# A change to a kernel

A Trainium2 kernel in raw Bass. Each change is traced through the code before it is run; then its result is given, and at the end why.

## The inputs

From the reference program:

~~~python
kernel_name = 'mk_flamingo_gated_d2_seqx_r8_d89b05'
~~~

The reference program's inputs, by name, type and shape:

~~~text
x: float32 [16, 64, 256]
ctx_2048: float32 [16, 64, 256]
mask_BxS2_ik0: int32 [16, 64]
g_xattn: float32 [2]
g_ffn: float32 [2]
L0_xattn_Wq: float32 [256, 256]
L0_xattn_bq: float32 [256]
L0_xattn_Wk: float32 [256, 256]
L0_xattn_bk: float32 [256]
L0_xattn_Wv: float32 [256, 256]
L0_xattn_bv: float32 [256]
L0_xattn_Wo: float32 [256, 256]
L0_xattn_bo: float32 [256]
L0_xattn_ln_gamma: float32 [256]
L0_xattn_ln_beta: float32 [256]
L0_xattn_residual_scale: float32 []
L0_ffn_rw1: float32 [256, 128]
L0_ffn_rw2: float32 [128, 8]
L0_ffn_w1: float32 [8, 256, 1024]
L0_ffn_b1: float32 [8, 1024]
L0_ffn_w2: float32 [8, 1024, 256]
L0_ffn_b2: float32 [8, 256]
L1_ffn_gate_weight: float32 [64, 256]
L1_ffn_inv_mapping: int32 [8, 8]
L1_ffn_mask_up_W: float32 [8, 256, 8]
L1_ffn_gate_W: float32 [8, 176, 256]
L1_ffn_gate_qa: float32 [8, 8, 8, 256]
L1_ffn_gate_qb: float32 [8, 8, 176, 8]
L1_ffn_gate_scale: float32 [8, 176]
L1_ffn_up_W: float32 [8, 176, 256]
L1_ffn_up_qa: float32 [8, 8, 8, 256]
L1_ffn_up_qb: float32 [8, 8, 176, 8]
L1_ffn_up_scale: float32 [8, 176]
L1_ffn_down_W: float32 [8, 256, 176]
L1_ffn_down_qa: float32 [8, 8, 8, 176]
L1_ffn_down_qb: float32 [8, 8, 256, 8]
L1_ffn_down_scale: float32 [8, 256]
L1_ffn_sh_gate_W: float32 [352, 256]
L1_ffn_sh_up_W: float32 [352, 256]
L1_ffn_sh_down_W: float32 [256, 352]
~~~

## The kernel

This version passes the check below. Parts that the changes do not touch are left out, as marked.

~~~python
from contextlib import ExitStack
import concourse.bass as bass
from concourse import mybir
ALU = mybir.AluOpType
ACT = mybir.ActivationFunctionType
AX = mybir.AxisListType
F32 = mybir.dt.float32
F32R = mybir.dt.float32r
I32 = mybir.dt.int32
ds = bass.ds
P = 128
B, S, D = 16, 64, 256
# ... lines 13 to 19 left out
E0, I0 = 8, 1024
C0 = I0 // P
E1, G1, K1, R1 = 64, 8, 8, 8
# ... lines 23 to 30 left out
KR = K1 * R1
CH = 512
NCH = T // CH
TC = CH // P
# ... lines 35 to 41 left out
WX, WL, WD, WA, WN = 0, 1024, 1408, 1920, 2176
# ... lines 43 to 45 left out
MS = 3 * K1
# ... lines 47 to 53 left out
    def __init__(self, engine, sem, base=0):
        self.engine, self.sem, self.base, self.n = engine, sem, base, 0
# ... lines 56 to 68 left out
def build(nc, x_in, ctxT_in, ctxTt_in, ctx2_in, mask_in, gx_in, gf_in, wq_in, wk_in, wv_in, wo_in, bqk_in,
          rows_in, rs_in, rw1_in, rw2_in, w1_in, b1_in, w2_in, b2_in, gw_in, inv_in, mu_in, wf_in, sc_in,
          ws_in, out):
    with ExitStack() as ctx:
        psum = [ctx.enter_context(nc.psum_tensor(f"bank{i}", [P, 512], F32)) for i in range(8)]
        def buf(name, shape, dt=F32, where=ctx):
            return where.enter_context(nc.sbuf_tensor(name, shape, dt))
        def sem(name):
            return ctx.enter_context(nc.semaphore(name))
        x = buf("x", [P, NT, D])
        ident = buf("ident", [P, P])
# ... lines 80 to 102 left out
        ce_done, ce_copied, nh_ready = sem("ce_done"), sem("ce_copied"), sem("nh_ready")
        nmr_ready = sem("nmr_ready")
        ce_in = [sem(f"ce_in{j}") for j in range(CB)]
        runs_ready, rank_done, pos_ready = sem("runs_ready"), sem("rank_done"), sem("pos_ready")
        dve_steps, pool_steps = Steps(nc.vector, sem("dve_step")), Steps(nc.gpsimd, sem("pool_step"))
        turns = sem("turns")
        xg = nc.dram_tensor("moe_rows", (NSLOT * ST, XW), F32).ap()
        xacc = nc.dram_tensor("moe_sum", (T + ST, D), F32).ap()
        xg_zero, routing_ready = sem("xg_zero"), sem("routing_ready")
        y_added = sem("y_added")
# ... lines 113 to 118 stand in the diff
                nc.gpsimd.tensor_tensor(kx[:, j, k, :, :], rows(keys, mask.shape[1]), each(mask, S), ALU.mult
                                        ).then_inc(kx_ready, 1)
        def over_tiles(engine, step, unrolled=False):
            def body(it, last):
                for s in range(XR):
                    after = [(XR * it + s + d, (s + d) % XR) for d in range(3)]
                    step(*(None if last and s + d >= XR else after[d] for d in range(3)))
            if unrolled:
                for it in range(NT // XR - 1):
                    body(it, False)
# ... lines 129 to 132 left out
        class Norm:
            var_ready, rstd_ready = sem("norm_var_ready"), sem("norm_rstd_ready")
            rows_ready, turned = sem("norm_rows_ready"), sem("norm_turned")
            def __init__(self, hn, norms, turns):
                self.hn, self.halves, self.tiles = hn, 2 * norms, NT * turns
# ... lines 138 to 140 left out
            def statistics(self, dve, v, scale2=None, src=None, before=None, stats_done=False):
                src = x if src is None else src
                for half in range(2):
                    tiles = slice(half * NT // 2, (half + 1) * NT // 2)
                    if before is not None:
# ... lines 146 to 152 left out
                    if scale2 is None:
                        nc.vector.tensor_scalar(var[:, tiles], mv[:, tiles, 1], EPS, None, ALU.add
                                                ).then_inc(self.var_ready, 1)
                    else:
                        nc.vector.tensor_scalar(var[:, tiles], mv[:, tiles, 1], scale2, EPS, ALU.mult,
                                                ALU.add).then_inc(self.var_ready, 1)
            def power(self, pool):
                for half in range(2):
                    tiles = slice(half * NT // 2, (half + 1) * NT // 2)
                    pool.wait_ge(self.var_ready, self.halves + half + 1)
                    nc.gpsimd.tensor_tensor(rstd[:, tiles], var[:, tiles], mhalf[:, tiles], ALU.pow
                                            ).then_inc(self.rstd_ready, 1)
            def normalise(self, dve, src=None):
                src = x if src is None else src
                for t in range(NT):
                    if t % (NT // 2) == 0:
                        dve.wait_ge(self.rstd_ready, self.halves + t // (NT // 2) + 1)
                    nc.vector.tensor_scalar(self.hn[:, t, :], src[:, t, :], mv[:, t, 0:1], rstd[:, t:t + 1],
                                            ALU.subtract, ALU.mult).then_inc(self.rows_ready, 1)
            def transpose(self, pe):
                for t in range(NT):
                    pe.wait_ge(self.rows_ready, self.tiles + t + 1)
                    for k in range(KT):
                        at = k * 2 * P + (t % 2) * P
                        last = nc.tensor.transpose(psum[t // 2][:, at:at + P], self.hn[:, t, k * P:(k + 1) * P],
                                                   ident[:, :])
# ... lines 179 to 222 left out
        with ExitStack() as s1:
# ... lines 224 to 261 left out
            with ExitStack() as s1a:
# ... lines 263 to 272 left out
                with nc.Block() as block:
# ... lines 274 to 295 left out
                    def _(pool):
# ... lines 297 to 305 left out
                        g(nc.gpsimd.memset(ident[:, :], 0.0))
                        g(nc.gpsimd.memset(hmask[:, :], 1.0))
                        g.wait()
                        nc.gpsimd.affine_select(out=ident[:, :], in_=ident[:, :], compare_op=ALU.not_equal, fill=1.0,
# ... lines 310 to 332 left out
                    def _(dve):
# ... lines 334 to 353 left out
                        v(nc.vector.tensor_scalar(ones_r[:, :], ident[:, :], 0.0, 1.0, ALU.mult, ALU.add))
# ... lines 355 to 357 left out
                        v(nc.vector.tensor_scalar(bpart[:, 1, :], brow[:, :].bitcast(F32), ident[:, 0:1], None,
                                                  ALU.mult))
                        v.wait()
                        for j in range(1, 3):
# ... lines 362 to 367 left out
                            v(nc.vector.scalar_tensor_tensor(to, brow[:, :].bitcast(F32), ident[:, j:j + 1],
# ... lines 369 to 371 left out
                    def _(pe):
                        pe.wait_ge(const_ready, 1)
                        pe.wait_ge(ld_x[0], 16)
                        for _ in range(6):
                            nc.tensor.matmul(psum[0][:, :], ident[:, :], x[:, 0:2, :].rearrange("p t d -> p (t d)"),
# ... lines 377 to 399 left out
                    def _(act):
# ... lines 401 to 425 left out
                        for j in range(4):
                            nc.scalar.activation(hT[:, :, 2 * P * j:2 * P * (j + 1)], n1.turned_bank(act, j),
                                                 ACT.Copy).then_inc(h_ready, 1)
# ... lines 429 to 434 left out
            with ExitStack() as s2:
# ... lines 436 to 442 left out
                o_turned, o_copied = sem2("o_turned"), sem2("o_copied")
                NI = B // XC
                with nc.Block() as block:
# ... lines 446 to 467 left out
                    def _(pe):
                        pe.sem_inc(v_done, XR)
                        pe.sem_inc(s_done, XC)
                        def values(tile):
                            n, s = tile
                            pe.wait_ge(o_copied, n + 1)
# ... lines 474 to 504 left out
                                    if hp == HP - 1:
                                        last.then_inc(pv_done, 1)
                        def turn(tile):
                            n, s = tile
                            pe.wait_ge(o_ready, n + 1 + XR)
                            for k in range(KT):
                                last = nc.tensor.transpose(psum[s][:, k * P:(k + 1) * P],
                                                           o[:, s, k * HT:(k + 1) * HT, :].rearrange(
                                                               "p h d -> p (h d)"), ident[:, :])
                            last.then_inc(o_turned, 1)
                        def step(tile, nxt, _):
# ... lines 516 to 521 stand in the diff
                                for e in range(2):
                                    const_row(pe, w2c, e)
                            pe.wait_ge(vx_ready, 4 * (tile[0] + 1))
                            turn(tile)
                        scores((0, 0))
                        values((0, 0))
                        over_tiles(pe, step, unrolled=True)
                    @block.vector
                    def _(dve):
                        dve.sem_inc(sc_ready, NR * XR)
                        dve.sem_inc(o_ready, XR)
# ... lines 533 to 564 left out
                        def step(tile, nxt, _):
                            if nxt is not None:
                                clip(nxt)
                            divide(tile)
                            if nxt is not None:
                                values(nxt)
# ... lines 571 to 574 left out
                    def _(act):
# ... lines 576 to 579 left out
                        act.sem_inc(o_copied, XR)
# ... lines 581 to 589 left out
                        def step(tile, nxt, _):
                            if nxt is not None:
                                exponentials(nxt)
# ... lines 593 to 595 left out
                            nc.scalar.activation(oT[:, :, ds(n * P, P)],
                                                 psum[s][:, 0:KT * P].rearrange("p (k t) -> p k t", k=KT),
                                                 ACT.Copy).then_inc(o_copied, 1)
                        exponentials((0, 0))
                        over_tiles(act, step)
            with ExitStack() as s3:
# ... lines 602 to 609 left out
                nd, n2 = Norm(dl, 1, 1), Norm(hn, 2, 1)
                w2c.append(hT[:, :, :].rearrange("p k t -> p (k t)"))
                hT_ready, r1_done, rg_ready, lg_done = sem("h3_ready"), sem("r1_done"), sem("rg_ready"), sem("lg_done")
                with nc.Block() as block:
# ... lines 614 to 620 left out
                    def _(pool):
# ... lines 622 to 656 left out
                                                pattern=[[-1, E0], [1, E0]], channel_multiplier=0).then_inc(const3, 1)
                        nd.power(pool)
                        n2.power(pool)
                    @block.tensor
                    def _(pe):
                        for j in range(NT // 2):
                            nc.tensor.matmul(psum[j][:, :], ones_r[:, :], rows(brow[:, :], 2), start=True, stop=False)
                        for t in range(NT):
                            for k in range(KT):
                                last = nc.tensor.matmul(psum[t // 2][:, (t % 2) * D:(t % 2 + 1) * D],
# ... lines 667 to 675 stand in the diff
                            if c == 1:
                                pe.wait_ge(ce_copied, CG)
                            for k in range(KT):
                                last = nc.tensor.matmul(psum[4 + c][:, :], rw1[:, k, :], hT[:, k, c * CH:(c + 1) * CH],
                                                        start=(k == 0), stop=(k == KT - 1))
                            last.then_inc(r1_done, 1)
                        for t in range(NT):
                            if t % TC == 0:
                                pe.wait_ge(rg_ready, t // TC + 1)
                            last = nc.tensor.matmul(psum[6][:, t * E0:(t + 1) * E0], rg[:, t * P:(t + 1) * P],
# ... lines 686 to 688 left out
                    def _(dve):
# ... lines 690 to 699 left out
                        dve.wait_ge(nd.rstd_ready, nd.halves + 2)
# ... lines 701 to 707 left out
                        n2.statistics(dve, v, before=onto_stream)
                        dve.wait_ge(n2.rstd_ready, n2.halves + 1)
                        nc.vector.scalar_tensor_tensor(nmr[:, :], mv[:, 0:NT // 2, 0], -1.0, rstd[:, 0:NT // 2],
                                                       ALU.mult, ALU.mult).then_inc(nmr_ready, 1)
                        dve.wait_ge(n2.rstd_ready, n2.halves + 2)
                        dve.wait_ge(n2.rows_ready, n2.tiles + NT // 2)
                        for t in range(NT // 2, NT):
                            nc.vector.tensor_scalar(hn[:, t, :], x[:, t, :], mv[:, t, 0:1], rstd[:, t:t + 1],
                                                    ALU.subtract, ALU.mult).then_inc(n2.rows_ready, 1)
# ... lines 717 to 719 left out
                    def _(act):
                        act.wait_ge(ce_done, E0)
                        for j in range(CG):
                            own = slice(32 * j, 32 * j + E0)
                            nc.scalar.activation(cst[own, :], psum[5][own, 0:D], ACT.Copy).then_inc(ce_copied, 1)
                        act.wait_ge(nmr_ready, 1)
                        for t in range(NT // 2):
                            nc.scalar.activation(hn[:, t, :], x[:, t, :], ACT.Identity, bias=nmr[:, t:t + 1],
                                                 scale=rstd[:, t:t + 1]).then_inc(n2.rows_ready, 1)
                        for j in range(4):
                            cols = slice(2 * P * j, 2 * P * (j + 1))
                            nc.scalar.activation(hT[:, :, cols], n2.turned_bank(act, j), ACT.Copy
                                                 ).then_inc(hT_ready, 1)
                        act.wait_ge(n2.rows_ready, n2.tiles + NT)
                        nc.scalar.activation(nh[:, :, :], hn, ACT.Copy).then_inc(nh_ready, 1)
# ... lines 735 to 752 left out
        n5 = Norm(rawb[:, 0:2048].rearrange("p (t d) -> p t d", t=NT), 3, 2)
        with ExitStack() as s4:
# ... lines 755 to 773 left out
            def halves(ap, h):
# ... lines 775 to 785 left out
            with nc.Block() as block:
                @block.sync
                def _(sp):
                    for done in tile_sems:
                        sp.sem_clear(done)
                    def weights(i):
# ... lines 792 to 798 left out
                        else:
                            sp.dma_start(halves(raw1[s], 0), w1[:, :, 0:CH]).then_inc(w1_in_sem[s], 16)
                            sp.dma_start(halves(raw1[s], 1), w1[:, :, CH:2 * CH]).then_inc(w1b_in, 16)
# ... lines 802 to 816 left out
                    sp.wait_ge(routing_ready, 1)
# ... lines 818 to 839 left out
                def _(pool):
# ... lines 841 to 851 left out
                    pool.wait_ge(pos_ready, 1)
# ... lines 853 to 877 left out
                    n5.power(pool)
                @block.tensor
                def _(pe):
                    for _ in range(7):
                        nc.tensor.matmul(psum[0][:, 0:D], ident[:, :], x[:, 0, :], start=True, stop=True)
                    pe.wait_ge(const3, 14)
                    pe.wait_ge(runs_ready, 1)
                    nc.tensor.matmul(psum[4][:, 0:(NT + 1) * E0], ones[:, :],
                                     runs[:, 3, 3:4 + NT, :].rearrange("p t e -> p (t e)"), start=True, stop=False)
                    nc.tensor.matmul(psum[4][:, 0:NT * E0], lower[:, :],
                                     runs[:, 0, 4:4 + NT, :].rearrange("p t e -> p (t e)"), start=False, stop=True
                                     ).then_inc(rank_done, 1)
# ... lines 890 to 895 stand in the diff
                                pe.wait_ge(take_ready, 2 * i + t // TC + 1)
                                for n, part in enumerate((nl, nh)):
                                    last = nc.tensor.matmul(turn_bank(i)[:, k * ST:(k + 1) * ST],
                                                            part[:, t, k * P:(k + 1) * P], take[i][:, t, :],
                                                            start=(t == 0 and n == 0), stop=(t == NT - 1 and n == 1))
                        last.then_inc(x_turned, 1)
                    def turn(i):
                        pe.wait_ge(xs_in[i % 4], 16 * (i // 4 + 1))
                        pe.wait_ge(xlo_ready, i - 1)
                        for t in range(tiles_of(i)):
                            for k in range(KT):
                                at = k * ST + t * P
                                last = nc.tensor.transpose(turn_bank(i)[:, at:at + P],
                                                           xs[:, i % 4, t, k * P:(k + 1) * P], ident[:, :])
# ... lines 910 to 960 left out
                    for t in range(NT):
                        last = nc.tensor.transpose(psum[6 + t // TC][:, (t % TC) * P:(t % TC + 1) * P],
                                                   wts[:, t, :], ident[:, :])
# ... lines 964 to 973 left out
                    pe.wait_ge(ylo_ready, 1)
                    for t in range(NT):
                        last_product(0, t, first=(t % 2 == 0))
                    output(NSLOT - 1)
                    for t in range(NT):
                        if t % TC == 0:
                            pe.wait_ge(w_copied, 1 + t // TC)
                        nc.tensor.matmul(psum[t // 2][:, (t % 2) * D:(t % 2 + 1) * D], watT[:, t * P:(t + 1) * P],
                                         cst[:, :], start=False, stop=False)
                        if t % 2 == 1:
# ... lines 984 to 989 stand in the diff
                    act.wait_ge(lm_ready, 1)
                    nc.scalar.activation(lg[:, :, :], lg[:, :, :], ACT.Exp).then_inc(ex_ready, 1)
                    nc.scalar.activation(hx[:, 1, :, 0:D], hn, ACT.Copy).then_inc(copied, 1)
                    nc.scalar.preload_act_table(ACT.Gelu)
                    def w2_hi(i):
                        s = i % 2
                        act.wait_ge(w2_in_sem[s], 16 * (i // 2 + 1))
                        if i >= 2:
                            act.wait_ge(y_done, i - 1)
                        nc.scalar.activation(whi[:, s, W2], raw2[s], ACT.Copy).then_inc(w2_high, 1)
                    def x_hi(i):
# ... lines 1001 to 1004 left out
                        if i < NB:
                            nc.scalar.activation(xhi[:, s, :, :].rearrange("p k t -> p (k t)"), turn_bank(i)[:, :],
                                                 ACT.Copy).then_inc(xhi_ready, 1)
                        else:
                            nc.scalar.activation(xhi[:, s, :, 0:P], by_k(turn_bank(i)[:, :])[:, :, 0:P], ACT.Copy
                                                 ).then_inc(xhi_ready, 1)
                    def gelu(i):
# ... lines 1012 to 1015 left out
                        for b in range(4):
# ... lines 1017 to 1024 left out
                            if i < NB:
                                nc.scalar.activation(hhi[:, s, 2 * b:2 * b + 2, :].rearrange("p m t -> p (m t)"),
                                                     ga[:, b, :], ACT.Copy).then_inc(hi_ready, 1)
                            else:
                                nc.scalar.activation(hhi[:, s, 2 * b:2 * b + 2, 0:P], by_k(ga[:, b, :])[:, :, 0:P],
                                                     ACT.Copy).then_inc(hi_ready, 1)
                    def y_out(i):
# ... lines 1032 to 1036 left out
                        for t in range(tiles_of(i)):
                            nc.scalar.activation(yb[:, s, t, :], y_bank(i)[:, t * D:(t + 1) * D], ACT.Copy,
                                                 scale=xs[:, i % 4, t, D + 1:D + 2]).then_inc(y_ready, 1)
                    x_hi(0)
                    for i in range(NSLOT):
# ... lines 1042 to 1047 left out
                        if i == 3:
                            nc.scalar.activation(ident_r[:, :], ident[:, :], ACT.Copy)
                            nc.scalar.activation(far_r[:, :], far[:, :], ACT.Copy)
                    def y_high(i):
                        act.wait_ge(y_done, i + 1)
                        nc.scalar.activation(xhi[:, i % 2, :, P:2 * P], by_k(y_bank(i)[:, 0:D]), ACT.Copy,
                                             scale=xs[:, i % 4, 0, D + 1:D + 2]).then_inc(yhi_ready, 1)
                    y_high(NSLOT - 2)
                    for c in range(NCH):
                        act.wait_ge(w_turned, c + 1)
                        act.wait_ge(w2_low, NSLOT)
                        nc.scalar.activation(watT[:, c * CH:(c + 1) * CH], psum[6 + c][:, :], ACT.Copy
                                             ).then_inc(w_copied, 1)
                    def shared_high(h):
                        act.wait_ge(ws_loaded, 16 * NS)
                        nc.scalar.activation(whi[:, h, WN:WN + SN], raw[:, h * SN:(h + 1) * SN], ACT.Copy
# ... lines 1064 to 1068 left out
                    for t in range(NT // 2):
                        nc.scalar.activation(n5.hn[:, t, :], x[:, t, :], ACT.Identity, bias=nmr[:, t:t + 1],
                                             scale=rstd[:, t:t + 1]).then_inc(n5.rows_ready, 1)
                    for j in range(4):
                        nc.scalar.activation(qT[:, :, 2 * P * j:2 * P * (j + 1)], n5.turned_bank(act, j), ACT.Copy,
                                             scale=QSCALE)
                @block.vector
                def _(dve):
# ... lines 1077 to 1107 left out
                    def position():
# ... lines 1109 to 1153 left out
                        nc.vector.tensor_scalar(expert[:, :], whose[:, :], float(1 - E0), None, ALU.add
                                                ).then_inc(routing_ready, 1)
# ... lines 1156 to 1162 left out
                        nc.vector.tensor_copy(pos[:, :, :].rearrange("p k t -> p (k t)"), posf[:, :]
                                              ).then_inc(pos_ready, 1)
# ... lines 1165 to 1197 left out
                    def first_split(h):
                        dve.wait_ge(w1b_in if h else w1_in_sem[0], 16)
                        nc.vector.tensor_copy(halves(whi[:, 0, W1], h), halves(raw1[0], h)).then_inc(w1_high, 1)
                        dve.wait_ge(w1_high, h + 1)
                        nc.vector.tensor_tensor(halves(wlo[:, 0, W1], h), halves(raw1[0], h),
                                                halves(whi[:, 0, W1], h).bitcast(F32), ALU.subtract
# ... lines 1204 to 1305 left out
                    n5.statistics(dve, v, before=add)
                    dve.wait_ge(n5.rstd_ready, n5.halves + 1)
                    nc.vector.scalar_tensor_tensor(nmr[:, :], mv[:, 0:NT // 2, 0], -1.0, rstd[:, 0:NT // 2],
                                                   ALU.mult, ALU.mult).then_inc(nmr5_ready, 1)
                    dve.wait_ge(n5.rstd_ready, n5.halves + 2)
                    dve.wait_ge(n5.rows_ready, n5.tiles + NT // 2)
                    for t in range(NT // 2, NT):
                        nc.vector.tensor_scalar(n5.hn[:, t, :], x[:, t, :], mv[:, t, 0:1], rstd[:, t:t + 1],
                                                ALU.subtract, ALU.mult).then_inc(n5.rows_ready, 1)
                    shared_low(0)
        sems2.close()
        with ExitStack() as s5:
            with ExitStack() as s6:
# ... lines 1319 to 1334 left out
                with nc.Block() as block:
# ... lines 1336 to 1356 left out
                    def _(pe):
# ... lines 1358 to 1364 left out
                            pe.wait_ge(s_read, KT * n + k + 1)
                            nc.tensor.matmul(psum[KT * s + k][:, :], ident_r[:, :], rows(far_r[:, :], HT),
                                             start=True, stop=False)
                            for h in range(2):
                                last = nc.tensor.matmul(psum[KT * s + k][h * S:(h + 1) * S, :],
                                                        qs[:, 2 * s + h, k, :],
                                                        kx[s][:, h, k, :, :].rearrange("p h s -> p (h s)"),
                                                        start=False, stop=True)
                            last.then_inc(s_done, 1)
                        def step(tile, nxt, _):
# ... lines 1375 to 1380 stand in the diff
                                for q in range(HP // KT):
                                    last = nc.tensor.transpose(psum[4 + k][:, q * P:(q + 1) * P],
                                                               sm[:, s, k, 2 * q:2 * q + 2, :].rearrange(
                                                                   "p h s -> p (h s)"), ident[:, :])
                                last.then_inc(p_turned, 1)
                            for k in range(1, KT):
                                if nxt is not None:
                                    scores(nxt, k)
                            pe.wait_ge(pt_ready, KT * (n + 1) + KT)
                            pe.wait_ge(o_added, n + 1)
                            pe.wait_ge(vx_ready, 2 * (2 * n + 2) + 2 * XC)
                            for hp in range(HP):
                                for h in range(2):
                                    last = nc.tensor.matmul(
                                        psum[6 + s][h * S:(h + 1) * S, hp * 2 * VC:(hp + 1) * 2 * VC],
                                        pt[:, s, hp, h * S:(h + 1) * S], vx[:, 2 * s + h, hp, :],
                                        start=True, stop=True)
                                    if hp == HP - 1:
# ... lines 1399 to 1405 stand in the diff
                        dve.sem_inc(o_added, XR)
                        def masked(tile):
                            n, s = tile
                            v = Steps(dve, mask_step, n * 2 * KT)
                            dve.wait_ge(p_turned, KT * (n + 1))
                            for k in range(KT):
                                dve.wait_ge(s_done, 2 * n + k + 1 + XC)
                                bank = psum[KT * s + k][:, :].rearrange("p (h s) -> p h s", s=S)
                                part = sm[:, s, k, :, :]
                                nc.vector.tensor_tensor(part, bank, rows(lo_b[:, :], HT), ALU.max
# ... lines 1416 to 1420 left out
                        def step(tile, nxt, _):
                            if nxt is not None:
                                masked(nxt)
# ... lines 1424 to 1439 left out
                    def _(act):
# ... lines 1441 to 1444 left out
                        def queries(tile):
                            n, s = tile
                            for h in range(2):
# ... lines 1448 to 1450 left out
                                nc.scalar.activation(qs[:, j, :, :], qT[:, :, ds((2 * n + h) * S, S)], ACT.Copy
# ... lines 1452 to 1471 left out
                        def step(tile, nxt, after):
                            n, s = tile
                            for k in range(KT):
# ... lines 1475 to 1477 left out
                                nc.scalar.activation(pt[:, s, k * 4:k * 4 + 4, :].rearrange("p q t -> p (q t)"),
                                                     psum[4 + k][:, :], ACT.Copy).then_inc(pt_ready, 1)
                            if after is not None:
                                queries(after)
                                values(after)
                            if nxt is not None:
                                exponentials(nxt)
# ... lines 1485 to 1496 left out
        with ExitStack() as s7:
# ... lines 1498 to 1500 left out
            wT = buf("wT", [4 * K1, G1, T], F32R, s7)
            scal = buf("scal", [P, NT, G1], F32, s7)
            selw = buf("selw", [4 * K1, P], F32R, s7)
            s1c = buf("s1c", [4 * K1, 2], F32, s7)
# ... lines 1505 to 1549 left out
            def high_part(s, part):
                a, b = WPARTS[part]
                nc.scalar.activation(whi[:, s, a:b], raw[:, a:b], ACT.Copy).then_inc(wh_ready, 1)
            with ExitStack() as s7a:
# ... lines 1554 to 1568 left out
                jk = buf("jk", [4 * K1, P], F32, s7a)
                pi = buf("pi", [4 * K1, 4], I32, s7a)
                pf = buf("pf", [4 * K1, 3], F32, s7a)
                n7 = Norm(hn, 4, 3)
# ... lines 1573 to 1579 left out
                with nc.Block() as block:
# ... lines 1581 to 1586 left out
                    def _(pool):
                        g = pool_steps
                        exact = dict(allow_small_or_imprecise_dtypes=True)
                        g(nc.gpsimd.iota(eidx[:, :], pattern=[[0, 1]], base=0, channel_multiplier=1, **exact))
                        g(nc.gpsimd.iota(pi[:, 0:1], pattern=[[0, 1]], base=0, channel_multiplier=1))
                        g(nc.gpsimd.iota(jk[:, :], pattern=[[0, 2], [1, K1], [0, R1]], base=0, channel_multiplier=0,
                                         **exact))
                        g.wait()
                        g(nc.gpsimd.memset(pre[:, :, E1:], 2.0))
                        g(nc.gpsimd.memset(wst[:, :, :, 3 * K1:4 * K1].bitcast(F32), 0.0))
                        g.wait()
                        pool.sem_inc(iota_ready, 1)
# ... lines 1599 to 1604 stand in the diff
                            if t % 2 == 0:
                                pe.wait_ge(hT_ready, t // 2 + 1)
                            for k in range(KT):
                                last = nc.tensor.matmul(psum[0][:, t * E1:(t + 1) * E1], hT[:, k, t * P:(t + 1) * P],
                                                        gw[:, k, :], start=(k == 0), stop=(k == KT - 1))
                        last.then_inc(g_done, 1)
                    @block.vector
                    def _(dve):
                        v = v7
                        n7.statistics(dve, v)
                        n7.normalise(dve)
# ... lines 1616 to 1639 left out
                                                    ALU.subtract).then_inc(nlo_ready, 1)
                    @block.scalar
                    def _(act):
                        for j in range(4):
                            nc.scalar.activation(hT[:, :, 2 * P * j:2 * P * (j + 1)], n7.turned_bank(act, j),
                                                 ACT.Copy).then_inc(hT_ready, 1)
                        act.wait_ge(hT_ready, 4)
                        for k in range(KT):
                            nc.scalar.activation(nhi[:, k, :], hT[:, k, :], ACT.Copy).then_inc(nhi_ready, 1)
                s_t, s_sg, s_hf, s_hi = sem("s_t_done"), sem("s_sg_ready"), sem("s_hf_ready"), sem("s_hi_ready")
# ... lines 1650 to 1655 stand in the diff
                ITEMS = NS * NCH
                UNITS = (P, IB)
                S_BANKS = (3, 7, 1, 2)
                ST_BANKS = (0, 4, 5, 6)
                with nc.Block() as block:
                    @block.sync
                    def _(sp):
                        sp.wait_ge(prep_ready, 1)
                        load_group(sp, 1)
                    @block.gpsimd
# ... lines 1666 to 1673 left out
                    def _(pe):
# ... lines 1675 to 1691 left out
                        def down(q):
                            h = q // NCH
                            pe.wait_ge(s_lo, 2 * q + 2)
                            for t in range(TC):
                                if q:
                                    pe.wait_ge(s_acc, TC * (q - 1) + t + 1)
                                tok = slice(t * P, (t + 1) * P)
                                ops = []
                                for m, r in enumerate(UNITS):
                                    at = WN + SD + m * D
                                    ops += [(a[0:r, q % 2, m, tok], w[0:r, h, at:at + D])
# ... lines 1703 to 1713 stand in the diff
                                last = nc.tensor.matmul(psum[7 * c][:, t * E1:(t + 1) * E1],
                                                        wdT[:, at:at + P], sel[:, :], start=True, stop=True)
                            last.then_inc(f_done, 1)
                        hidden(0)
                        by_place(0)
                        by_place(1)
                        hidden(1)
                        pe.wait_ge(z_ready, 2)
# ... lines 1722 to 1727 stand in the diff
                        pe.wait_ge(s_hf, 2 * ITEMS)
                        for q in range(2):
                            for c in range(NCH):
                                for t in range(TC):
                                    last = nc.tensor.transpose(psum[ST_BANKS[q * NCH + c]][:, t * P:(t + 1) * P],
                                                               wst[:, c * TC + t, 4 * q:4 * q + 4, :].bitcast(F32
# ... lines 1734 to 1739 stand in the diff
                        def split(q):
                            if q > 1:
                                dve.wait_ge(s_dn, TC * (q - 1))
                            for m, r in enumerate(UNITS):
                                dve.wait_ge(s_t, 3 * q + 2 + m)
                                dve.wait_ge(s_sg, 2 * q + m + 1)
                                if q:
                                    dve.wait_ge(s_lo, 2 * q)
                                up = psum[5 + m][m * UB:m * UB + r, :]
                                nc.vector.tensor_tensor(hf[0:r, m, :], sg[0:r, m, :], up, ALU.mult
# ... lines 1750 to 1765 left out
                        halves = [slice(c * TC, (c + 1) * TC) for c in range(NCH)]
                        for h in halves:
# ... lines 1768 to 1771 left out
                        for c, h in enumerate(halves):
# ... lines 1773 to 1788 left out
                        def views(h):
                            flat, z = big[:, 0, h, :], big[:, 1, h, :]
                            f3, z3 = (a.rearrange("p t (g k) -> p t g k", k=K1) for a in (flat, z))
                            return flat, z, f3, z3, z.rearrange("p t (g k) -> p (t g) k", k=K1)
                        for c, h in enumerate(halves):
# ... lines 1794 to 1806 left out
                            nc.vector.tensor_tensor(zg, zg, each(tg8[:, 1, h, :].rearrange("p t g -> p (t g)"), K1),
# ... lines 1808 to 1810 left out
                        for c, h in enumerate(halves):
# ... lines 1812 to 1817 left out
                            v(nc.vector.tensor_tensor(zg, zg, each(tg8[:, 0, h, :].rearrange("p t g -> p (t g)"), K1),
                                                      ALU.mult))
                            v.wait()
                            nc.vector.tensor_copy(wst[:, h, :, 0:K1], z3).then_inc(hi_ready, 1)
                            dve.wait_ge(hi_ready, c + 1)
                            nc.vector.tensor_tensor(wst[:, h, :, 2 * K1:3 * K1], z3,
                                                    wst[:, h, :, 0:K1].bitcast(F32), ALU.subtract
# ... lines 1825 to 1830 left out
                        for g in range(4):
                            nc.vector.tensor_copy(wT[:, g, CH:2 * CH],
                                                  psum[ST_BANKS[1]][g * 4 * K1:(g + 1) * 4 * K1, :])
                        accumulate(3)
                    @block.scalar
                    def _(act):
# ... lines 1837 to 1843 left out
                        def high(q):
                            for m, r in enumerate(UNITS):
                                act.wait_ge(s_hf, 2 * q + m + 1)
                                nc.scalar.activation(hhi[0:r, q % 2, m, :], hf[0:r, m, :], ACT.Copy
                                                     ).then_inc(s_hi, 1)
                        halves = [slice(c * TC, (c + 1) * TC) for c in range(NCH)]
                        for c, h in enumerate(halves):
# ... lines 1851 to 1853 left out
                        for c in range(NCH):
                            act.wait_ge(wd_turned, c + 1)
                            nc.scalar.activation(wdT[:, c * CH:(c + 1) * CH], psum[1 + c][0:E1, :], ACT.Copy
# ... lines 1857 to 1859 left out
                        for c, h in enumerate(halves):
# ... lines 1861 to 1864 left out
                        high_part(0, 0)
                        high_part(0, 1)
                        for c, h in enumerate(halves):
                            act.wait_ge(hi_ready, c + 1)
                            nc.scalar.activation(wst[:, h, :, K1:2 * K1], wst[:, h, :, 0:K1].bitcast(F32), ACT.Copy
                                                 ).then_inc(st_ready, 1)
                        silu(2)
                        high(2)
                        silu(3)
                        high(3)
                        for n in (0, 2, 3):
# ... lines 1876 to 1882 stand in the diff
                xlo = buf("xlo", [P, NCH, KT, CH], F32R, s8)
                we = buf("we", [P, NCH, CH], F32, s8)
                spare = raw[:, WN:WN + 3 * CH].rearrange("p (j c) -> p j c", j=3)
                waf = spare[:, 0, :]
                wahi = buf("wahi", [P, CH], F32R, s8)
                walo = buf("walo", [P, CH], F32R, s8)
                sg0 = spare[:, 1, :]
                sg1 = buf("sg1", [IB, CH], F32, s8)
                h0f = spare[:, 2, :]
                h1f = buf("h1f", [P, CH], F32, s8)
                h0hi = buf("h0hi", [P, NCH, CH], F32R, s8)
# ... lines 1894 to 1923 left out
                with nc.Block() as block:
# ... lines 1925 to 1952 left out
                    def _(pe):
# ... lines 1954 to 1975 left out
                        def body(prev, i, nxt):
                            if i is not None:
# ... lines 1978 to 1980 left out
                            if i is not None:
# ... lines 1982 to 1991 left out
                            if nxt is not None:
                                mixed(nxt)
                            if i is not None:
# ... lines 1995 to 1998 left out
                            if prev is not None:
                                wait(pe, "hlo_ready", 2 * prev["n"] + 2)
                                if i is None:
# ... lines 2002 to 2006 left out
                            if i is not None:
                                stream(i, 2, src)
                            if i is not None:
# ... lines 2010 to 2019 left out
                            if prev is not None:
# ... lines 2021 to 2029 left out
                                output(0, 0)
                                if i is not None:
                                    wait(pe, "we_ready", n + 1)
                                wait(pe, "acc_ready", TC * (m - 1) + 2)
                                output(1, 0)
                                wait(pe, "wadlo_ready", m + 1)
                                for t in range(TC):
                                    if t >= 2:
                                        wait(pe, "acc_ready", TC * (m - 1) + t + 1)
                                        if t == 2 and nxt is not None:
# ... lines 2040 to 2046 stand in the diff
                        def mix(i):
                            n = i["n"]
                            for k in range(KT):
                                wait(dve, "mu_done", KT * n + k + 1)
                                wait(dve, "xhi_ready", KT * (n - 1) + k + 1)
                                wait(dve, "xlo_ready", KT * (n - 1) + k + 1)
                                nc.vector.tensor_tensor(xef[:, k, :], psum[k][:, :], hT[:, k, cols(i)], ALU.add
                                                        ).then_inc(q8["xef_ready"], 1)
                            for k in range(KT):
                                wait(dve, "xhi_ready", KT * n + k + 1)
# ... lines 2057 to 2068 left out
                        def body(prev, i, nxt):
                            if i is not None:
# ... lines 2071 to 2078 left out
                            if nxt is not None:
                                mix(nxt)
                            if prev is not None:
# ... lines 2082 to 2089 left out
                            if i is not None:
# ... lines 2091 to 2097 left out
                            if prev is not None:
                                accumulate(prev, [0])
                            if i is not None:
# ... lines 2101 to 2104 left out
                            if prev is not None:
                                accumulate(prev, range(1, TC))
                            if i is not None:
# ... lines 2108 to 2118 left out
                    def _(act):
                        def mix(i):
                            for k in range(KT):
                                wait(act, "xef_ready", KT * i["n"] + k + 1)
                                nc.scalar.activation(xhi[:, i["c"], k, :], xef[:, k, :], ACT.Copy
# ... lines 2124 to 2134 left out
                        def body(prev, i, nxt):
                            if i is not None:
# ... lines 2137 to 2139 left out
                                nc.scalar.activation(we[:, c, :], psum[3][:, :], ACT.Copy).then_inc(q8["we_ready"], 1)
                                wait(act, "waf_ready", n + 1)
                                nc.scalar.activation(wahi[:, :], waf, ACT.Copy).then_inc(q8["wahi_ready"], 1)
                            if i is not None and i["c"] == 1:
                                high(i, 1)
                            if nxt is not None:
                                mix(nxt)
                            if prev is not None:
                                m, cp = prev["n"], prev["c"]
                                wait(act, "wadf_ready", m + 1)
                                nc.scalar.activation(h1hi[UB:P, cp, :], h1f[UB:P, :], ACT.Copy
                                                     ).then_inc(q8["wadhi_ready"], 1)
                            if i is not None:
# ... lines 2153 to 2159 left out
                                nc.scalar.activation(h0hi[:, c, :], h0f, ACT.Copy).then_inc(q8["hhi_ready"], 1)
                                wait(act, "hf_ready", 2 * n + 2)
                                nc.scalar.activation(h1hi[0:IB, c, :], h1f[0:IB, :], ACT.Copy
# ... lines 2163 to 2201 left out
        n, _, c = a.shape
# ... lines 2203 to 2243 left out
~~~

## The check

Each version is built for the chip and then run in the instruction-level simulator with its race detector on. The run must end, and the outputs must be finite and agree with the reference within bounds. A version can fail by a data race, a semaphore race, a deadlock, NaN or inf, wrong values, a read of memory that it has not written, or a refusal by the build. The simulator fills memory that was never written with NaN and refuses most reads of bytes that still belong to an earlier tile.

## Change 1, to the kernel above

~~~diff
--- before.py
+++ after.py
@@ -113,6 +113,9 @@
         ws_loaded, ws_ready, wsh_ready = sem("ws_loaded"), sem("ws_ready"), sem("wsh_ready")
         wts_ready, w_turned, w_copied, add_done = sem("wts_ready"), sem("w_turned"), sem("w_copied"), sem("add_done")
         ys_in = [sem(f"ys_in{j}") for j in range(NT // 2)]
+        def keep_awake(unread, times):
+            for _ in range(times):
+                nc.tensor.matmul(unread, ident[:, :], ident[:, :], start=True, stop=True)
         def split_keys(pool, keysT, kx, kx_ready, b, j, mask):
             for k in range(KT):
                 keys = keysT[:, k, ds(b * S, S)]
@@ -516,6 +519,9 @@
                             if nxt is not None:
                                 scores(nxt)
                             product(tile)
+                            if tile[0] == 1:
+                                pe.wait_ge(o_copied, nxt[0] + 1)
+                                keep_awake(psum[nxt[1]][:, 0:P], 12)
                             if nxt is not None:
                                 values(nxt)
                             if nxt is None:
@@ -667,9 +673,15 @@
                                                         oT[:, k, t * P:(t + 1) * P], wo[:, k, :], start=False,
                                                         stop=(t % 2 == 1 and k == KT - 1))
                             last.then_inc(wo_done, 1)
+                        spare = psum[7][:, 0:P]
                         for e in range(2, E0):
                             const_row(pe, w2c, e)
+                            if e >= E0 // 2:
+                                keep_awake(spare, 6)
+                        pe.wait_ge(n2.var_ready, n2.halves + 1)
+                        keep_awake(spare, 4)
                         n2.transpose(pe)
+                        keep_awake(spare, 3)
                         pe.wait_ge(ld3, 32)
                         pe.wait_ge(hT_ready, 4)
                         for c in range(NCH):
@@ -890,6 +902,11 @@
                     pe.wait_ge(cnt_ready, 2)
                     nc.tensor.matmul(psum[5][:, 0:2 * E0], ones[:, :], cnt[:, :, :].rearrange("p k e -> p (k e)"),
                                      start=True, stop=True).then_inc(cnt_done, 1)
+                    keep_awake(psum[0][:, 0:P], 12)
+                    pe.wait_ge(routing_ready, 1)
+                    keep_awake(psum[0][:, 0:P], 3)
+                    pe.wait_ge(pos_ready, 1)
+                    keep_awake(psum[0][:, 0:P], 3)
                     def gather(i):
                         for k in range(KT):
                             for t in range(NT):
@@ -984,6 +1001,11 @@
                             pe.wait_ge(ylo_ready, 2)
                             last_product(1, t - 1)
                             last_product(1, t, last=True).then_inc(add_done, 1)
+                    keep_awake(psum[6][:, 0:P], 5)
+                    pe.wait_ge(n5.rstd_ready, n5.halves + 1)
+                    keep_awake(psum[6][:, 0:P], 4)
+                    pe.wait_ge(n5.var_ready, n5.halves + 2)
+                    keep_awake(psum[6][:, 0:P], 2)
                     n5.transpose(pe)
                 @block.scalar
                 def _(act):
@@ -1375,6 +1397,8 @@
                             if nxt is not None:
                                 scores(nxt, 0)
                             n, s = tile
+                            if nxt is None:
+                                keep_awake(psum[0][:, 0:P], 4)
                             for k in range(KT):
                                 pe.wait_ge(e_ready, KT * n + k + 1 + KT * XR)
                                 pe.wait_ge(pt_ready, KT * n + k + 1)
@@ -1399,7 +1423,9 @@
                                         last.then_inc(pv_done, 1)
                         for k in range(KT):
                             scores((0, 0), k)
+                        keep_awake(psum[4][:, 0:P], 8)
                         over_tiles(pe, step)
+                        keep_awake(psum[0][:, 0:P], 6)
                     @block.vector
                     def _(dve):
                         dve.sem_inc(s_read, KT * XR)
@@ -1599,6 +1625,11 @@
                         n7.power(pool)
                     @block.tensor
                     def _(pe):
+                        keep_awake(psum[4][:, 0:P], 5)
+                        pe.wait_ge(n7.var_ready, n7.halves + 1)
+                        keep_awake(psum[4][:, 0:P], 4)
+                        pe.wait_ge(n7.rstd_ready, n7.halves + 1)
+                        keep_awake(psum[4][:, 0:P], 1)
                         n7.transpose(pe)
                         pe.wait_ge(ld7, 32)
                         for t in range(NT):
@@ -1650,6 +1681,7 @@
                 s_lo, s_dn, s_acc = sem("s_lo_ready"), sem("s_dn_done"), sem("s_acc_ready")
                 spent = hn[:, :, :].rearrange("p (b j u) d -> p b j (u d)", b=2, j=2)
                 sg = spent[:, 0]
+                wT_copied = sem("wT_copied")
                 hf = spent[:, 1]
                 hhi = buf("hhi7", [P, 2, 2, CH], F32R, s7a)
                 hlo = buf("hlo7", [P, 2, 2, CH], F32R, s7a)
@@ -1703,11 +1735,14 @@
                                             for a, w in ((hlo, whi), (hhi, wlo), (hhi, whi))]
                                 product(psum[S_BANKS[t]][:, 0:D], 6, ops).then_inc(s_dn, 1)
                         def by_place(c):
+                            if c:
+                                keep_awake(psum[3][:, D:D + P], 2)
                             pe.wait_ge(wd_ready, c + 1)
                             for t in range(TC):
                                 last = nc.tensor.transpose(psum[1 + c][0:E1, t * P:(t + 1) * P],
                                                            pr[:, c * TC + t, :], ident[:, :])
                             last.then_inc(wd_turned, 1)
+                            keep_awake(psum[3][:, D:D + P], 2)
                             pe.wait_ge(wdT_ready, c + 1)
                             for t in range(TC):
                                 at = (c * TC + t) * P
@@ -1722,6 +1757,7 @@
                         down(0)
                         hidden(2)
                         down(1)
+                        keep_awake(psum[0][:, 0:P], 11)
                         hidden(3)
                         down(2)
                         pe.wait_ge(st_ready, 2 * NCH)
@@ -1734,6 +1770,8 @@
                                                                    ).rearrange("p g k -> p (g k)"), ident[:, :])
                                 last.then_inc(st_turned, 1)
                         down(3)
+                        pe.wait_ge(wT_copied, 4)
+                        keep_awake(psum[ST_BANKS[0]][:, 0:P], 7)
                     @block.vector
                     def _(dve):
                         v = v7
@@ -1876,7 +1914,8 @@
                             act.wait_ge(st_turned, n + 1)
                             for g in range(4):
                                 nc.scalar.activation(wT[:, n // NCH * 4 + g, (n % NCH) * CH:(n % NCH + 1) * CH],
-                                                     psum[ST_BANKS[n]][g * 4 * K1:(g + 1) * 4 * K1, :], ACT.Copy)
+                                                     psum[ST_BANKS[n]][g * 4 * K1:(g + 1) * 4 * K1, :], ACT.Copy
+                                                     ).then_inc(wT_copied, 1)
             with ExitStack() as s8:
                 xef = buf("xef", [P, KT, CH], F32, s8)
                 xhi = buf("xhi", [P, NCH, KT, CH], F32R, s8)
@@ -2040,7 +2079,9 @@
                                             wait(pe, "xef_ready", KT * nxt["n"] + KT)
                                         output(t, 0)
                                     output(t, 1).then_inc(q8["dn_done"], 1)
+                        keep_awake(psum[7][:, 0:P], 2)
                         mixed(item_of(0, 0, 0))
+                        keep_awake(psum[7][:, 0:P], 9)
                         over_items(pe, body)
                     @block.vector
                     def _(dve):
~~~

### Trace

1. Hunks in order.
- `keep_awake(unread, times)`: fp32 matmuls of `ident` by `ident`, [128,128], `start=True, stop=True`.
- s2 step: at `tile[0] == 1`, a wait on `o_copied` and 12 writes to `psum[nxt[1]]`.
- s3: writes to `psum[7]`, a wait on `n2.var_ready`.
- s4 start: writes to `psum[0]`, waits on `routing_ready` and `pos_ready`.
- s4 end: writes to `psum[6]`, waits on `n5.rstd_ready` and `n5.var_ready`.
- s6: `psum[0]` in the last step, `psum[4]` before the loop, `psum[0]` after it.
- s7a first block: `psum[4]`, waits on `n7.var_ready` and `n7.rstd_ready`.
- s7a second block: new semaphore `wT_copied`, writes to `psum[3][:, D:D+P]`, `psum[0]`, and `psum[ST_BANKS[0]]` after `wT_copied` 4; the ScalarE wT copies now increment.
- s8: `psum[7]` before and after `mixed`.

2. Is the helper legal? `ident` is an SBUF fp32 [P, P] buffer from the outer context, filled in the first block. The passing code already multiplies with it as the stationary operand (`psum[0][:, 0:D], ident[:, :], x[:, 0, :]`). The output is 128 fp32 columns, 512 bytes, inside one 2 KiB bank. As the Trainium skill's PSUM page says, a `first_mm` matmul clears has_written over the whole bank on the quadrants it writes. So each target bank must hold no open group, in any column. The columns written must hold no data still to be read, and by the page's bank × quadrant rule every other engine's access in that bank must be ordered against the new writes.

3. s2. At tile (1,1) the successor is (2,0), so the wait is `o_copied >= 3`. `act.sem_inc(o_copied, XR)` gives 2 and the copy of tile 0 out of `psum[0]` gives 3. That copy followed tile 0's `turn`, which waited for `o_ready`, so the divide had finished as well. `values(nxt)` comes next with the same wait, `o_copied, n + 1` = 3, so no new cycle arises. The loop is unrolled, so `tile[0] == 1` compares Python integers, and `nxt` exists there.

4. s3, bank 7. The printed uses are banks 0..3 (wo and the n2 transposes), 4 and 5 (`psum[4 + c]`), 5 for the const rows (`psum[5][own, 0:D]`) and 6 for the logits. Would the start flag break the const rows? They sit in bank 5, and the zero region is one bank. The body of `const_row` is left out, but ScalarE reads its result only from bank 5. `n2.halves` = 4, so the wait is for 5. `nd` brings the count to 4, and the first half of `n2.statistics` brings 5. Its `before=onto_stream` concerns the wo products, and `wo_done` is issued earlier on TensorE. No printed producer needs the n2 transposes first.

5. s4 start. Bank 0 is already written by seven warm-up matmuls at the head of the same queue, while the rank and count results are in banks 4 and 5. Can the waits close a cycle? `routing_ready` and `pos_ready` come from VectorE inside `position()`. The TensorE inputs visible for routing, `rank_done` and `cnt_done`, precede the waits. If VectorE waited for `x_turned` before calling `position()`, TensorE would stop ahead of `gather`. The calls and lines 1109 to 1153 are left out, so this remains a residual risk and not a finding.

6. s4 end. Bank 6 held the `wts` transposes. ScalarE reads `psum[6 + c]` into `watT` with `w_copied`, and TensorE waits for `1 + t // TC`, that is 1 and 2, in the preceding loop. If `output(NSLOT - 1)` used bank 6, its consumers lead to `ylo_ready` 2, which is also waited for. `n5.halves` = 6, so the waits are rstd 7 and var 8. VectorE runs both halves of the statistics after `add_done`, whose increments all precede on TensorE. GpSimd's `power` then needs only `var_ready`. No cycle.

7. s6. Scores banks are `KT * s + k`: 0 and 1 for s=0, 2 and 3 for s=1. Before the loop bank 4 is idle, and its first transposes follow on the same queue. In a middle trip `nxt` is not None, so nothing is added. In the last step the tile is (7,1). Does VectorE still read bank 0 for tile 6? Step 6 waited `e_ready` for both k of tile 6. Those exponentials consume `sm`, whose source is the `ALU.max` reading `psum[KT * s + k]`. The chain orders the read before the four added writes. The six after the loop hit the same bank with no further scores in it.

8. s7a first block. Bank 4 is outside banks 0..3 of the n7 transposes and bank 0 of the gate product. `n7.halves` = 8, both waits are for 9, and VectorE and GpSimd reach them without TensorE: `n7.statistics(dve, v)` has no `before`.

9. `by_place`. Bank 3 is `S_BANKS[0]`, first written by `down(0)`, which comes after both calls. Its reader, the accumulation, follows `s_dn`. Shared hidden products are read from banks 5 and 6 (`psum[5 + m]`); the third bank is not printed, but banks 1, 2, 0 and 7 are taken by `by_place`, and 4 fits. Thus nobody reads bank 3 while columns 256..383 are written.

10. Eleven writes to bank 0 come after `down(1)`. Bank 0 held `psum[7 * c]` for c=0. `down(0)` overwrites bank 7, the c=1 result, right after `pe.wait_ge(z_ready, 2)`. The same per-half code reads c=0 earlier, so the count of 2 covers bank 0 too, though the incrementing line is left out. The ST transposes into bank 0 come later on TensorE with their own start.

11. `wT_copied`. The increment is within `for g in range(4)`, so the total is 3 × 4 = 12. Does 4 mean bank 0 is drained? The order is `n in (0, 2, 3)`, so the first four are all of n=0, reading `psum[ST_BANKS[0]]` = bank 0. The Trainium skill's PSUM page calls the ScalarE queue strict FIFO, and each increment sits on its copy. All increments have one source, so reaching 4 identifies exactly those copies. ScalarE needs `st_turned` 1, issued before `down(3)`; no cycle. The name is created before the block. One semaphore is added; the total cannot be formed.

12. s8. `mixed` uses `psum[k]`, 0 and 1; `we` is in bank 3. Bank 7 has no earlier product in this block, and any later group there starts after these writes on TensorE. The output banks are not printed, but no output can be pending before the first body.

13. Every new write lands in an idle or drained bank on the printed lines, and values never flow out of it. The riskiest accesses are the eleven writes to bank 0, closed by `pe.wait_ge(z_ready, 2)`, and the last seven, closed by `wT_copied` 4. The hidden call order around `pos_ready` is the main remaining doubt. The forecast is a pass.

Verdict before the run: it passes the check (chance of passing: 82 in 100).

### Result

The version passed the check. It also gave the right result on a Trainium2 chip.

## Why change 1 passed

A near version failed with a data race:

~~~text
PsumBankConflict: PSUM bank conflict (core 0): PE WRITE(bank0) and the earlier Activation READ(bank0) both use PSUM bank 0, partitions 0-31, and nothing orders them: the earlier instruction is Activation instruction #32 and engine PE is only synchronized with Activation instructions through #31.
Prior Instruction I-988 : ACT Activation out=[dt.float32@oT_set:R[Activation_tmp_986][[2048, 128], [1024, 2], [1, 128]]] in=[dt.float32@bank0_set:[[512, 128], [1, 256]], 0, 1, 0] func=ActivationFunctionType.Copy  update:S[o_copied]++1
[cut]
~~~

From that version to this one:

~~~diff
--- before.py
+++ after.py
@@ -521,5 +521,6 @@
                             product(tile)
                             if tile[0] == 1:
-                                keep_awake(psum[0][:, D:D + P], 12)
+                                pe.wait_ge(o_copied, nxt[0] + 1)
+                                keep_awake(psum[nxt[1]][:, 0:P], 12)
                             if nxt is not None:
                                 values(nxt)
@@ -1681,4 +1682,5 @@
                 spent = hn[:, :, :].rearrange("p (b j u) d -> p b j (u d)", b=2, j=2)
                 sg = spent[:, 0]
+                wT_copied = sem("wT_copied")
                 hf = spent[:, 1]
                 hhi = buf("hhi7", [P, 2, 2, CH], F32R, s7a)
@@ -1756,5 +1758,5 @@
                         hidden(2)
                         down(1)
-                        keep_awake(psum[3][:, D:D + P], 11)
+                        keep_awake(psum[0][:, 0:P], 11)
                         hidden(3)
                         down(2)
@@ -1769,5 +1771,6 @@
                                 last.then_inc(st_turned, 1)
                         down(3)
-                        keep_awake(psum[3][:, D:D + P], 7)
+                        pe.wait_ge(wT_copied, 4)
+                        keep_awake(psum[ST_BANKS[0]][:, 0:P], 7)
                     @block.vector
                     def _(dve):
@@ -1912,5 +1915,6 @@
                             for g in range(4):
                                 nc.scalar.activation(wT[:, n // NCH * 4 + g, (n % NCH) * CH:(n % NCH + 1) * CH],
-                                                     psum[ST_BANKS[n]][g * 4 * K1:(g + 1) * 4 * K1, :], ACT.Copy)
+                                                     psum[ST_BANKS[n]][g * 4 * K1:(g + 1) * 4 * K1, :], ACT.Copy
+                                                     ).then_inc(wT_copied, 1)
             with ExitStack() as s8:
                 xef = buf("xef", [P, KT, CH], F32, s8)
~~~

The weakest place is the filler inside the s2 step. At tile (1,1) the successor is (2,0), so the 12 matmuls write `psum[0]`. ScalarE copies tile 0 out of that bank into `oT` with `psum[s][:, 0:KT * P]`, incrementing `o_copied`. The semaphore starts at 2 from `act.sem_inc(o_copied, XR)`, so the added `pe.wait_ge(o_copied, nxt[0] + 1)` asks for 3, exactly that copy.

The near version wrote `psum[0][:, D:D + P]` with no wait for that copy before it. Its message names the pair: PE WRITE on bank0 against I-988, a Copy reading 256 columns of bank0 and updating `o_copied`, with PE synchronized only through Activation #31 while the copy is #32. Columns 256 to 383 do not overlap columns 0 to 255, yet it conflicts. The deciding rule, in the message and in the Trainium skill's PSUM page, is that two engines must be ordered per bank and 32-partition quadrant, not per address. The passing code got this order from the same wait in `values(nxt)`; the filler comes before that call, so it needs its own. The wait adds no cycle, since `values(nxt)` makes it next anyway. The page describes such collisions as a hardware error; no chip run of the near version is shown.

The trace in hindsight. The forecast was right. Step 3 decided it: it counted 2 plus 1 to `o_copied >= 3`, tied that to the copy out of `psum[0]`, and saw the same wait in `values(nxt)`. Step 2 had already set the right test, the whole bank and not the columns. Steps 5, 6, 9, 10 and 12 leaned on left-out lines: the body of `position()`, the bank of `output(NSLOT - 1)`, the third hidden bank ("4 fits"), the increments of `z_ready` and the s8 output banks. The pass settles that the `routing_ready` and `pos_ready` waits close no cycle, and that the checker finds no conflict in those banks. Step 13 ranked two bank-0 fillers above the s2 one, which is where the near version's reported conflict lay.

To carry over. When filler matmuls are put ahead of existing work on TensorE, check the last reader of the whole target bank, disjoint columns included, and whether the wait covering that reader comes before the filler or only with the work after it.
